# A change to a kernel

A Trainium2 kernel in raw Bass. Each change is traced through the code before it is run; then its result is given, and at the end why.

## The inputs

The reference program's inputs, by name, type and shape:

~~~text
x: float32 [2, 1024, 256]
ctx_1024: float32 [2, 64, 256]
g_xattn: float32 [1]
g_ffn: float32 [1]
L0_xattn_Wq: float32 [256, 16, 64]
L0_xattn_bq: float32 [16, 64]
L0_xattn_Wk: float32 [256, 16, 64]
L0_xattn_bk: float32 [16, 64]
L0_xattn_Wv: float32 [256, 16, 64]
L0_xattn_bv: float32 [16, 64]
L0_xattn_Wo: float32 [16, 64, 256]
L0_xattn_bo: float32 [256]
L0_ffn_W_gate_router: float32 [256, 8]
L0_ffn_expert_bias: float32 [8]
L0_ffn_Wg: float32 [8, 256, 192]
L0_ffn_Wu: float32 [8, 256, 192]
L0_ffn_Wd: float32 [8, 192, 256]
L0_ffn_Wg_s: float32 [256, 192]
L0_ffn_Wu_s: float32 [256, 192]
L0_ffn_Wd_s: float32 [192, 256]
~~~

## The kernel

This version passes the check below. Parts that the changes do not touch are left out, as marked.

~~~python
from contextlib import ExitStack
import concourse.bass as bass
from concourse import mybir
F32 = mybir.dt.float32
F32R = mybir.dt.float32r
I32 = mybir.dt.int32
U32 = mybir.dt.uint32
ALU = mybir.AluOpType
ACT = mybir.ActivationFunctionType
AX_X = mybir.AxisListType.X
P = 128
B, SEQ, D = 2, 1024, 256
KV = 64
H, DH = 16, 64
HP = H // 2
HK = H * KV
KC = D // P
E, F = 8, 192
FH = F // 2
TOKENS = B * SEQ
T = TOKENS // P
TB = SEQ // P
TOPK = 2
SLOT_TILES = (TOKENS * TOPK + E * (P - 1)) // P
Q = SLOT_TILES + 1
RING = 4
TURNS = 2
# ... lines 28 to 35 stand in the diff
ROUTE_EPS = 1e-20
FAR = 8192.0
BIG = 3.0e38
def flamingo_layer(nc, x, ctx_kv, g_xattn, g_ffn, Wq, bq, Wk, bk, Wv, bv, Wo, bo,
                   W_router, expert_bias, Wg, Wu, Wd, Wg_s, Wu_s, Wd_s, out):
    stack = ExitStack()
    with stack:
        def sb(name, shape, dt=F32):
            return stack.enter_context(nc.sbuf_tensor(name, shape, dt))
        def sem(name):
            return stack.enter_context(nc.semaphore(name))
# ... lines 47 to 55 left out
        q_sum = sb("q_sum", [P, HP])
# ... lines 57 to 64 stand in the diff
        gates = sb("gates", [P, 2])
        tgate = sb("tgate", [P, 2])
        half_tgf = sb("half_tgf", [P, 1])
# ... lines 68 to 83 left out
        pT_lo = sb("pT_lo", [P, HP, P], F32R)
# ... lines 85 to 90 left out
        silu_first = sb("silu_first", [P, 1])
        rstd2 = sb("rstd2", [P, 1])
        shift2 = sb("shift2", [P, 1])
        xn2 = sb("xn2", [P, KEEP, ROW])
        xn2T_hi = [sb(f"xn2T_hi{q}", [P, KC, P], F32R) for q in range(2)]
        xn2T_lo = [sb(f"xn2T_lo{q}", [P, KC, P], F32R) for q in range(2)]
        tanh_g = sb("tanh_g", [P, F])
# ... lines 98 to 105 stand in the diff
        upper_f = late_hid[:, 0, 0:P]
        upper = sb("upper", [P, P], F32R)
        ones_r = sb("ones_r", [P, P], F32R)
        before = sb("before", [P, E, E])
# ... lines 110 to 117 left out
        mask = sb("mask", [P, T, E], F32R)
        carry = sb("carry", [P, E], F32R)
# ... lines 120 to 130 left out
        tile_off = sb("tile_off", [1, Q])
# ... lines 132 to 138 stand in the diff
        xg = [probs[:, RING * D + k * ROW:RING * D + (k + 1) * ROW] for k in range(RING - 1)]
        xg.append(pT_hi[:, :, :].rearrange("p c s -> p (c s)")[:, 0:ROW].bitcast(F32))
# ... lines 141 to 154 left out
        raw_ds = fb("raw_ds", [FH, 2, D])
# ... lines 156 to 163 left out
        bank = [stack.enter_context(nc.psum_tensor(f"bank{i}", [P, 512], F32)) for i in range(2, 8)]
        scores_ps = stack.enter_context(nc.psum_tensor("scores_ps", [P, HK], F32))
# ... lines 166 to 168 left out
        rank_at, count_ps = route[:, 0:4 * E], route[:, 32:32 + E]
# ... lines 170 to 172 left out
        lhT_ps = pT_ps
        late_ps = [scores_ps[:, 0:512], scores_ps[:, 512:1024], att_ps]
# ... lines 175 to 178 left out
        rows_dram = nc.dram_tensor("rows_dram", [(PAD_TILE + 1) * P, ROW], F32, kind="Internal").ap()
# ... lines 180 to 190 left out
        const_route = sem("const_route")
# ... lines 192 to 195 left out
        rank_ps_done = sem("rank_ps_done")
# ... lines 197 to 202 stand in the diff
        pads_put = sem("pads_put")
# ... lines 204 to 208 left out
        gathered = [sem(f"gathered{k}") for k in range(RING)]
        scattered = [sem(f"scattered{k}") for k in range(RING)]
# ... lines 211 to 217 left out
        ehT_hi_done = sem("ehT_hi_done")
# ... lines 219 to 225 stand in the diff
        plane1_added = sem("plane1_added")
        late_read = sem("late_read")
# ... lines 228 to 244 left out
        wsh_hi_done = sem("wsh_hi_done")
        wsh_done = sem("wsh_done")
# ... lines 247 to 274 left out
        tanh_done = sem("tanh_done")
# ... lines 276 to 283 stand in the diff
        w_hi_done = sem("w_hi_done")
# ... lines 285 to 287 left out
        GC = HP // NG
        FOLD_JOBS = HP // 2
        B_BANKS = [bank[i] for i in (0, 1, 2, 4, 5)]
# ... lines 291 to 294 left out
        def expert_loop(eng, step):
            turns = (SLOT_TILES - 5 - 2 * RING) // (TURNS * RING)
# ... lines 297 to 315 left out
        def after(eng, s, n):
            if not isinstance(n, int) or n > 0:
                eng.wait_ge(s, n)
        def store(eng, c):
            b, t = c // (TB // 2), 2 * c % TB
            eng.dma_start(out[b, t * P:(t + 2) * P, :].rearrange("(t p) d -> p t d", p=P),
                          x_sb[:, 2 * c:2 * c + 2, :]).then_inc(out_stored, 16)
# ... lines 323 to 335 stand in the diff
            sp.dma_start(ctx_sb[:, :], ctx_kv.rearrange("b s d -> (b s) d")).then_inc(ld_ctx, 16)
# ... lines 337 to 352 left out
            sp.dma_start(raw_sh[:, :, 2 * F:], W_router.rearrange("(k p) e -> p k e", p=P)).then_inc(ld_sh, 16)
            sp.dma_start(raw_ds[:, :, :], Wd_s.rearrange("(k p) d -> p k d", p=FH)).then_inc(ld_sh, 16)
            sp.dma_start(x_sb[:, TB:T, :], x[1].rearrange("(t p) d -> p t d", p=P)).then_inc(ld_x[1], 16)
            sp.wait_ge(B_done, HP)
            sp.wait_ge(wsh_done, 2)
            for e in range(E):
                q = e % 2
                after(sp, w_lo_done, e - 1)
                for half, W in enumerate((Wg, Wu)):
# ... lines 362 to 364 left out
            sp.dma_start(rows_dram[PAD_TILE * P:(PAD_TILE + 1) * P, :], pad_rows[:, :]).then_inc(pads_put, 16)
            for n in range(4):
                if n < 2:
                    sp.wait_ge(w_lo_done, E - 1 + n)
                else:
# ... lines 370 to 376 stand in the diff
            for r in range(KEEP):
                sp.wait_ge(rows_put[r], 16 * TOPK * T // KEEP)
            sp.wait_ge(pads_put, 16 * (E + 1))
            def expert_step(j, k, i):
                n = j + RING
                if k % RING == 0 and in_tiles(n):
                    sp.load(src_regs, tile_src[0:1, bass.ds(n, RING)])
                    sources[:] = [sp.snap(r, min_val=0, max_val=PAD_TILE * P) for r in src_regs]
                if in_tiles(n):
# ... lines 386 to 394 stand in the diff
                sp.wait_ge(scattered[r], 16 * len(range(r, SLOT_TILES, RING)))
            sp.wait_ge(late_added, NB)
# ... lines 397 to 400 left out
        def _(pool):
# ... lines 402 to 407 left out
            nc.gpsimd.affine_select(out=ident[:, :], in_=ident[:, :], compare_op=ALU.not_equal, fill=1.0,
                                    base=0, pattern=[[-1, P]], channel_multiplier=1).then_inc(const_step, 1)
# ... lines 410 to 414 left out
            nc.gpsimd.iota(iota_e[:, :], [[1, E]], base=0, channel_multiplier=0,
                           allow_small_or_imprecise_dtypes=True).then_inc(const_route, 1)
            nc.gpsimd.iota(base_tiles[:, :], [[REGION, E]], base=0, channel_multiplier=0,
                           allow_small_or_imprecise_dtypes=True).then_inc(const_route, 1)
            nc.gpsimd.iota(iota_q[:, :], [[1, Q]], base=0, channel_multiplier=0,
                           allow_small_or_imprecise_dtypes=True).then_inc(const_route, 1)
            nc.gpsimd.memset(xn2[:, :, D:ROW], 0.0).then_inc(pad_ready, 1)
            nc.gpsimd.memset(pad_rows[:, :], 0.0).then_inc(pad_ready, 1)
            pool.wait_ge(pad_ready, 2)
            nc.gpsimd.iota(pair_row[:, :], [[TOPK * P, T]], base=0, channel_multiplier=TOPK,
                           allow_small_or_imprecise_dtypes=True).then_inc(const_route, 1)
# ... lines 426 to 435 stand in the diff
                ts = slice(b * TB, (b + 1) * TB)
                pool.wait_ge(mv1_done, (b + 1) * TB)
                nc.gpsimd.tensor_scalar(ve1[:, ts], mv1[:, ts, 1], LN_EPS, None, ALU.add).then_inc(ln1_step, 1)
# ... lines 439 to 441 left out
                nc.gpsimd.tensor_tensor(shift1[:, ts], mv1[:, ts, 0], rstd1[:, ts], ALU.mult).then_inc(ln1_step, 1)
                pool.wait_ge(ln1_step, 4 * b + 3)
                nc.gpsimd.tensor_scalar(shift1[:, ts], shift1[:, ts], -1.0, 1.0, ALU.mult, ALU.add).then_inc(ln1_step, 1)
# ... lines 445 to 454 left out
            def put_batch(b, part=slice(None)):
                pool.wait_ge(slot_done, b + 1)
                pool.wait_ge(payload_done, b + 1)
                for t in list(range(*BATCHES[b]))[part]:
                    put_rows(t)
# ... lines 460 to 468 left out
            def step(t, q):
# ... lines 470 to 500 left out
                if t == 13:
                    put_batch(2, slice(2, 3))
                if t == 14:
                    put_batch(3, slice(0, 1))
                if t == 15:
# ... lines 506 to 513 stand in the diff
            def expert_step(j, k, i):
                s = j - 2
                ks = (k - 2) % RING
                if in_tiles(s):
                    pool.wait_ge(ycopy_done, s + 1)
                    pool.sem_inc(pool_held, 1)
                    nc.gpsimd.indirect_dma_start(routed_dram[:, :], bass.IndirectOffsetOnAxis(ap=sct_idx[(k - 2) % (2 * RING)][:, 0:1], axis=0),
                                                 y_sb[ks][:, :], None, bounds_check=TOPK * TOKENS - 1,
                                                 oob_is_err=False).then_inc(scattered[ks], 16)
                if isinstance(j, int) and 0 <= j < NB // 2:
# ... lines 524 to 532 stand in the diff
            nc.scalar.activation(tgate[:, :], gates[:, :], ACT.Tanh).then_inc(gates_done, 1)
            act.wait_ge(gates_done, 1)
            nc.scalar.activation(half_tgf[:, :], tgate[:, 1:2], ACT.Copy, scale=0.5).then_inc(gates_done, 1)
            for j in range(HP // 2):
                act.wait_ge(q_beta_done, j + 1)
                for c in (2 * j, 2 * j + 1):
                    nc.scalar.activation(WqT[:, c, :], bank[j][:, (c % 2) * D:(c % 2 + 1) * D], ACT.Identity,
                                         scale=DH ** -0.5, bias=q_beta[:, c:c + 1]).then_inc(wqT_done, 1)
            for kc in range(KC):
                for j in range(FOLD_JOBS):
                    n = kc * FOLD_JOBS + j
                    act.wait_ge(A_ps, n + 1)
                    nc.scalar.activation(fold_cols(A_hi[:, :, kc, :], j), fold_ps(n), ACT.Copy).then_inc(A_hi_done, 1)
            act.wait_ge(ln1_step, 4)
            def B_high(pairs):
                for c in pairs:
                    act.wait_ge(B_ps, c + 1)
                    nc.scalar.activation(B_hi[:, :, c, :], B_BANKS[c % 5][:, :].rearrange("p (b d) -> p b d", b=B),
                                         ACT.Copy, scale=tgate[:, 0:1]).then_inc(B_hi_done, 1)
            def between(t):
# ... lines 553 to 561 stand in the diff
            def gates_of_shared(v):
                act.wait_ge(h_done, v + 1)
                nc.scalar.activation(exp_neg[:, v, :], h_ps[:, 2 * F:2 * F + E], ACT.Exp,
                                     scale=-1.0).then_inc(logit_done, 1)
                after(act, gact_done, v)
                nc.scalar.activation(tanh_g[:, :], h_ps[:, 0:F], ACT.Tanh, scale=0.5).then_inc(tanh_done, 1)
            def second_norm(w):
# ... lines 569 to 571 left out
                nc.scalar.activation(xn2[:, w % KEEP, 0:D], x_sb[:, w, :], ACT.Identity,
                                     scale=rstd2[:, 0:1], bias=shift2[:, 0:1]).then_inc(xn2_done, 1)
            def high_xn2(w, q):
                act.wait_ge(x2T_done, w + 1)
# ... lines 576 to 586 stand in the diff
                scores_first = t < 2
# ... lines 588 to 624 left out
                if 2 + E <= t < 6 + E:
# ... lines 626 to 629 left out
                    nc.scalar.activation(Wd_hi[:, 4 * n:4 * n + 4, :], raw_d[n % 2][:, :, :], ACT.Copy).then_inc(wd_hi_done, 1)
            token_loop(step, between)
            def late_copy(z):
                act.wait_ge(late_done, z + 1)
# ... lines 634 to 654 stand in the diff
                if in_tiles(n):
                    act.wait_ge(gT_done, n + 1)
                    after(act, eh_done, n - 1)
                    nc.scalar.activation(xnT_hi[(k + 1) % 2][:, :, :], gT_ps[(k + 1) % 2][:, 0:D].rearrange("p (k s) -> p k s", k=KC),
                                         ACT.Copy).then_inc(gT_hi_done, 1)
                if in_tiles(j):
                    act.wait_ge(eh_done, j + 1)
                    after(act, ehid_done, j)
                    nc.scalar.activation(gate_act[:, :], eh_ps[k % 2][:, 0:F], ACT.Silu).then_inc(esilu_done, 1)
                if in_tiles(d):
                    act.wait_ge(ehT_done, d + 1)
# ... lines 666 to 675 stand in the diff
        @block.vector
        def _(dve):
            dve.wait_ge(ctxT_ps, 1)
            nc.vector.tensor_copy(ctxT[:, :, :], bank[0][:, 0:KC * P].rearrange("p (k s) -> p k s", k=KC)).then_inc(ctxT_done, 1)
            nc.vector.tensor_scalar(bias_cols[:, 0:HP], bank[0][:, 256:256 + HP], DH ** -0.5 / D, None, ALU.mult).then_inc(ctxT_done, 1)
# ... lines 681 to 713 left out
            def finish_v():
                dve.wait_ge(zeroed, 3)
                for g in range(NG):
                    dve.wait_ge(kv_ps, NG + g + 1)
                    pairs = slice(g * GC, (g + 1) * GC)
                    for p in range(2):
                        rows = slice(64 * p, 64 * p + 64)
                        nc.vector.tensor_tensor(vT[rows, pairs, :, 64 * p:64 * p + 64],
                                                bank[4 + g][rows, :].rearrange("q (c b k) -> q c b k", b=B, k=KV),
                                                bias_cols[rows, 2 * HP + g * GC:2 * HP + (g + 1) * GC].unsqueeze(2).unsqueeze(3)
                                                .to_broadcast([64, GC, B, KV]), ALU.add).then_inc(kv_done, 1)
            def B_low(pairs):
                for c in pairs:
                    dve.wait_ge(B_hi_done, c + 1)
                    nc.vector.scalar_tensor_tensor(out=B_lo[:, :, c, :],
                                                   in0=B_BANKS[c % 5][:, :].rearrange("p (b d) -> p b d", b=B),
                                                   scalar=tgate[:, 0:1], in1=B_hi[:, :, c, :].bitcast(F32),
                                                   op0=ALU.mult, op1=ALU.subtract).then_inc(B_done, 1)
            def shared_low():
# ... lines 733 to 741 stand in the diff
            def chain(ins):
                steps[0] += 1
                ins.then_inc(route_step, 1)
                dve.wait_ge(route_step, steps[0])
            def choose(b):
                a, z = BATCHES[b]
                g = z - a
                part = score_at[:, 0:g * E].rearrange("p (t e) -> p t e", e=E)
                first = e_at[:, 0:g * TOPK].rearrange("p (t k) -> p t k", k=TOPK)
                dve.wait_ge(logit_done, z)
                chain(nc.vector.tensor_scalar(part, exp_neg[:, a:z, :], 1.0, None, ALU.add))
                chain(nc.vector.reciprocal(part, part))
                chain(nc.vector.tensor_tensor(choice[:, 0:g, :], part,
                                              expert_b[:, :].unsqueeze(1).to_broadcast([P, g, E]), ALU.add))
                for t in range(g):
                    largest = nc.vector.max(top[:, t, :], choice[:, t, :])
                chain(largest)
                for t in range(g):
                    index = nc.vector.max_index(top_e[:, t, :], top[:, t, :], choice[:, t, :])
                chain(index)
                nc.vector.tensor_tensor(first[:, :, 0], top_e[:, 0:g, 0], top_e[:, 0:g, 1], ALU.min)
                chain(nc.vector.tensor_tensor(first[:, :, 1], top_e[:, 0:g, 0], top_e[:, 0:g, 1], ALU.max))
                chain(nc.vector.tensor_tensor(hot[:, a:z, :, :], iota_e[:, :].unsqueeze(1).unsqueeze(1).to_broadcast([P, g, TOPK, E]),
                                              first.unsqueeze(3).to_broadcast([P, g, TOPK, E]), ALU.is_equal))
                r = a % KEEP
                n = min(g, KEEP - r)
                after(dve, rows_put[(z - 1) % KEEP], 16 * TOPK * ((z - 1) // KEEP))
                put = nc.vector.tensor_copy(xn2[:, r:r + n, D:D + TOPK], first[:, 0:n, :])
                if n < g:
                    put = nc.vector.tensor_copy(xn2[:, 0:g - n, D:D + TOPK], first[:, n:g, :])
                put.then_inc(payload_done, 1)
                with nc.allow_low_precision(reason="sums of zeros and ones"):
# ... lines 774 to 780 stand in the diff
                g = z - a
                rank = rank_at[:, 0:g * E].rearrange("p (t e) -> p t e", e=E)
                dve.wait_ge(rank_ps_done, b + 1)
                chain(nc.vector.tensor_tensor(hot_val[:, a:z, :, :], hot[:, a:z, :, :],
                                              rank.unsqueeze(2).to_broadcast([P, g, TOPK, E]), ALU.mult))
                with nc.allow_low_precision(reason="row numbers, whole and under 2 ** 15"):
                    nc.vector.tensor_reduce(slot_i[:, a:z, :], hot_val[:, a:z, :, :], AX_X, ALU.add).then_inc(slot_done, 1)
                if last:
                    return
                dve.wait_ge(mask_done, b + 1)
                chain(nc.vector.tensor_reduce(part_ps, mask[:, a:z, :].bitcast(F32).rearrange("p t e -> p e t"), AX_X, ALU.add))
# ... lines 792 to 797 stand in the diff
                chain(nc.vector.tensor_tensor(tiles_ps, ctiles_ps, base_tiles[:, :], ALU.subtract))
                chain(nc.vector.tensor_tensor(start_prod[:, :, :], before[:, :, :],
# ... lines 800 to 806 stand in the diff
                chain(nc.vector.tensor_tensor(tile_gap[:, :, :], cmp_ps[0:1, :, :],
                                              gap[0:1, :].unsqueeze(1).to_broadcast([1, Q, E]), ALU.mult))
                chain(nc.vector.tensor_reduce(tile_off[:, :], tile_gap[:, :, :], AX_X, ALU.add))
                chain(nc.vector.tensor_tensor(tile_off[:, :], tile_off[:, :], iota_q[0:1, :], ALU.add))
                nc.vector.tensor_scalar(tile_src[:, :], tile_off[:, :], float(PAD_TILE), float(P), ALU.min,
                                        ALU.mult).then_inc(tile_src_done, 1)
                chain(nc.vector.tensor_reduce(tile_e[:, :], cmp_ps, AX_X, ALU.add))
# ... lines 814 to 819 stand in the diff
                                               op0=ALU.add, op1=ALU.mult).then_inc(gact_done, 1)
                dve.wait_ge(gact_done, v + 1)
                nc.vector.tensor_tensor(late_hid[:, v, :], gate_act[:, :], h_ps[:, F:2 * F], ALU.mult).then_inc(hid_done, 1)
            def low_xn2(w, q):
# ... lines 824 to 835 stand in the diff
                dve.wait_ge(xn_done, t + 1)
                nc.vector.tensor_tensor(x_sb[:, t, :], att_ps[:, 0:D], x_sb[:, t, :], ALU.add).then_inc(x2_done, 1)
                dve.wait_ge(x2_done, t + 1)
                after(dve, mv2_done, t)
# ... lines 840 to 843 left out
            def step(t, q):
# ... lines 845 to 861 left out
                if inside(m):
                    dve.wait_ge(exp_done, m + 1)
                    after(dve, inv_done, m)
                    nc.vector.tensor_reduce(row_sum[:, :], prob[1 - q][:, :].rearrange("p (h k) -> p h k", k=KV),
                                            AX_X, ALU.add).then_inc(sum_done, 1)
                    dve.wait_ge(sum_done, m + 1)
                    after(dve, norm_done, m)
                    nc.vector.reciprocal(row_inv[:, :], row_sum[:, :]).then_inc(inv_done, 1)
                if t == -1:
                    B_low(range(HP // 2, HP))
# ... lines 872 to 877 stand in the diff
                    dve.wait_ge(scores_done, u + 1)
                    after(dve, sub_done, u)
# ... lines 880 to 882 left out
                if inside(u):
                    dve.wait_ge(max_done, u + 1)
                    after(dve, pT_done, 2 * t + 2)
                    nc.vector.tensor_tensor(prob[q][:, :].rearrange("p (h k) -> p h k", k=KV), sc,
                                            row_max[:, :].unsqueeze(2).to_broadcast([P, H, KV]),
                                            ALU.subtract).then_inc(sub_done, 1)
                for b, (_, z) in enumerate(BATCHES):
                    if z + 1 == t:
# ... lines 891 to 916 stand in the diff
            def pick():
                chain(nc.vector.tensor_tensor(hot_val[:, :, :, :], hot[:, :, :, :],
                                              score[:, :, :].unsqueeze(2).to_broadcast([P, T, TOPK, E]), ALU.mult))
# ... lines 920 to 927 left out
            def expert_step(j, k, i):
# ... lines 929 to 950 left out
                if in_tiles(c):
                    dve.wait_ge(ey_done, c + 1)
                    after(dve, scattered[kc], 16 * ring_turn(j, k, i, -2))
                    nc.vector.tensor_copy(y_sb[kc][:, :], ey_ps[k % 2][:, 0:D]).then_inc(ycopy_done, 1)
                if in_tiles(d):
                    dve.wait_ge(ehT_hi_done, d + 1)
                    nc.vector.tensor_tensor(hT_lo[:, :, :], ehT_ps[kx][0:FH, 0:2 * P].rearrange("p (k s) -> p k s", k=2),
                                            hT_hi[:, :, :].bitcast(F32), ALU.subtract).then_inc(ehT_lo_done, 1)
            expert_loop(dve, expert_step)
# ... lines 960 to 981 stand in the diff
        def _(pe):
# ... lines 983 to 988 left out
            def project(W_sb, loaded):
                for g in range(NG):
                    pe.wait_ge(*loaded[g])
                    for c in range(g * GC, (g + 1) * GC):
                        for k in range(KC):
                            mm = nc.tensor.matmul(bank[4 + g][:, (c % GC) * P:(c % GC + 1) * P],
# ... lines 995 to 1021 left out
            def fold_v():
                pe.wait_ge(kv_done, 4 * NG)
                for c in range(HP):
                    after(pe, B_done, c - 4)
                    for b in range(B):
# ... lines 1027 to 1029 left out
                        mm = nc.tensor.matmul(B_BANKS[c % 5][:, b * D:(b + 1) * D], vT[:, c, b, :], Wo_sb[:, c, :],
                                              start=(c > 0), stop=True)
                    mm.then_inc(B_ps, 1)
            def between(t):
                if t == 0:
                    pe.wait_ge(B_done, HP)
                if t == 2:
                    pe.wait_ge(wsh_done, 2)
                if t == 2:
                    pe.wait_ge(upper_done, 1)
            def split_product(out_ap, a_hi, a_lo, b_hi, b_lo, first, last):
                nc.tensor.matmul(out_ap, a_hi, b_hi, start=first, stop=False)
                nc.tensor.matmul(out_ap, a_hi, b_lo, start=False, stop=False)
                return nc.tensor.matmul(out_ap, a_lo, b_hi, start=False, stop=last)
            def shared_up(v, q):
                pe.wait_ge(x2T_lo_done, v + 1)
                after(pe, hid_done, v)
                after(pe, logit_done, v)
                for k in range(KC):
                    mm = split_product(h_ps[:, 0:2 * F + E], xn2T_hi[q][:, k, :], xn2T_lo[q][:, k, :],
                                       Wsh_hi[:, k, :], Wsh_lo[:, k, :], k == 0, k == KC - 1)
# ... lines 1051 to 1067 stand in the diff
                pe.wait_ge(mask_done, b + 1)
                pe.wait_ge(carry_done, b + 1)
                nc.tensor.matmul(rank_at[:, 0:g * E], upper[:, :], mask[:, a:z, :].rearrange("p t e -> p (t e)"),
                                 start=True, stop=False, skip_group_check=True)
                for n in range(1, g):
                    nc.tensor.matmul(rank_at[:, n * E:g * E], ones_r[:, :], mask[:, a:z - n, :].rearrange("p t e -> p (t e)"),
                                     start=False, stop=False, skip_group_check=True)
                nc.tensor.matmul(rank_at[:, 0:g * E], ones_r[:, :], carry[:, :].unsqueeze(1).to_broadcast([P, g, E]),
                                 start=False, stop=True, skip_group_check=True).then_inc(rank_ps_done, 1)
            def transpose_xn2(w):
                pe.wait_ge(xn2_done, w + 1)
                pe.wait_ge(xT_lo_done, min(w + 4, T))
                for k in range(KC):
                    mm = nc.tensor.transpose(xT_ps[:, k * P:(k + 1) * P], xn2[:, w % KEEP, k * P:(k + 1) * P], ident[:, :])
# ... lines 1082 to 1092 left out
            def step(t, q):
                u, v, w = t + 2, t - 2, t - 1
                if inside(u):
# ... lines 1096 to 1098 left out
                    for k in range(KC):
                        mm = nc.tensor.transpose(xT_ps[:, k * P:(k + 1) * P], xn[q][:, k * P:(k + 1) * P], ident[:, :])
# ... lines 1101 to 1103 left out
                if inside(t):
                    pe.wait_ge(norm_done, t + 1)
                    for h in range(2):
                        after(pe, pT_lo_done, 2 * t - 1 + h)
                        for c in range(4):
                            mm = nc.tensor.transpose(pT_ps[h][:, c * P:(c + 1) * P],
                                                     prob[q][:, (4 * h + c) * P:(4 * h + c + 1) * P], ident[:, :])
                        mm.then_inc(pT_done, 1)
# ... lines 1112 to 1117 stand in the diff
                    pe.wait_ge(xT_lo_done, u + 1)
                    after(pe, sub_done, u)
                    b = u // TB
                    for half in range(2):
                        cols = slice(half * 512, half * 512 + 512)
                        acc = scores_ps[:, cols]
                        for k in range(KC):
                            mm = split_product(acc, xnT_hi[q][:, k, :], xnT_lo[q][:, k, :],
# ... lines 1126 to 1133 left out
            shared_up(T - 2, T % 2)
            pe.wait_ge(pT_lo_done, 2 * T)
            late_transpose(0)
# ... lines 1137 to 1153 stand in the diff
            late_down(NB - 1)
# ... lines 1155 to 1157 left out
            pe.wait_ge(late_read, NB)
# ... lines 1159 to 1223 left out
~~~

## The check

Each version is built for the chip and then run in the instruction-level simulator with its race detector on. The run must end, and the outputs must be finite and agree with the reference within bounds. A version can fail by a data race, a semaphore race, a deadlock, NaN or inf, wrong values, a read of memory that it has not written, or a refusal by the build. The simulator fills memory that was never written with NaN and refuses most reads of bytes that still belong to an earlier tile.

## Change 1, to the kernel above

~~~diff
--- before.py
+++ after.py
@@ -28,8 +28,10 @@
 ROW = D + 4
 REGION = T + 1
 PAD_TILE = E * REGION
-BATCHES = [(0, 4), (4, 7), (7, 10), (10, 12), (12, 14), (14, 16)]
-NB = 12
+BATCHES = [(0, 4), (4, 7), (7, 10), (10, 12), (12, 14), (14, 15), (15, 16)]
+COUNTED = 3
+PAD_ROWS = T - BATCHES[COUNTED][1] + 1
+NB = 11
 PLANE = 4
 KEEP = 8
 LN_EPS = 1e-5
@@ -57,8 +59,8 @@
         q_beta = sb("q_beta", [P, HP])
         Wsh_hi = sb("Wsh_hi", [P, KC, 2 * F + E], F32R)
         Wsh_lo = sb("Wsh_lo", [P, KC, 2 * F + E], F32R)
-        Wds_hi = sb("Wds_hi", [FH, 2, D], F32R)
-        Wds_lo = sb("Wds_lo", [FH, 2, D], F32R)
+        Wds = sb("Wds", [FH, 2, D])
+        lhT = [sb(f"lhT{q}", [FH, 2, P]) for q in range(2)]
         ident = sb("ident", [P, P])
         bo_row = sb("bo_row", [1, D])
         half_row = sb("half_row", [1, P])
@@ -98,8 +100,7 @@
         gate_act = sb("gate_act", [P, F])
         hid = sb("hid", [P, F])
         late_hid = sb("late_hid", [P, T, F])
-        lhT_hi, lhT_lo = [[pT_lo[0:FH, 4 * q + 2 * n:4 * q + 2 * n + 2, :] for q in range(2)] for n in range(2)]
-        hT_hi, hT_lo = lhT_hi[0], lhT_lo[0]
+        hT_hi, hT_lo = [pT_lo[0:FH, 2 * n:2 * n + 2, :] for n in range(2)]
         iota_e = sb("iota_e", [P, E])
         iota_q = sb("iota_q", [P, Q])
         base_tiles = sb("base_tiles", [P, E])
@@ -132,7 +133,8 @@
         tile_src = sb("tile_src", [1, Q], I32)
         tile_row = sb("tile_row", [1, RING + Q + RING], I32)
         pad_row = sb("pad_row", [1, E], I32)
-        low_tiles = sb("low_tiles", [1, 1], I32)
+        low_turns = sb("low_turns", [1, RING], I32)
+        ring_ahead = sb("ring_ahead", [1, RING])
         pad_rows = sb("pad_rows", [P, ROW])
         sct_idx = [sb(f"sct_idx{k}", [P, 1], I32) for k in range(2 * RING)]
         y_sb = [probs[:, k * D:(k + 1) * D] for k in range(RING)]
@@ -197,6 +199,7 @@
         slot_done = sem("slot_done")
         carry_done = sem("carry_done")
         count_ps_done = sem("count_ps_done")
+        pads_ps_done = sem("pads_ps_done")
         pad_row_done = sem("pad_row_done")
         pad_ready = sem("pad_ready")
         rows_put = [sem(f"rows_put{r}") for r in range(KEEP)]
@@ -219,7 +222,7 @@
         ehT_lo_done = sem("ehT_lo_done")
         ey_done = sem("ey_done")
         ycopy_done = sem("ycopy_done")
-        low_tiles_done = sem("low_tiles_done")
+        low_turns_done = sem("low_turns_done")
         plane0_loaded = [sem(f"plane0_loaded{c}") for c in range(T // PLANE)]
         plane1_loaded = [sem(f"plane1_loaded{c}") for c in range(CHUNKS)]
         plane0_added = sem("plane0_added")
@@ -276,8 +279,7 @@
         gact_done = sem("gact_done")
         hid_done = sem("hid_done")
         lhT_ps_done = sem("lhT_ps_done")
-        lhT_hi_done = sem("lhT_hi_done")
-        lhT_lo_done = sem("lhT_lo_done")
+        lhT_done = sem("lhT_done")
         late_done = sem("late_done")
         late_added = sem("late_added")
         raw_loaded = [sem("raw_loaded0"), sem("raw_loaded1")]
@@ -323,13 +325,14 @@
         def load_plane(eng, k, t, n, loaded):
             rows = routed_dram[t * TOPK * P:(t + n) * TOPK * P, :].rearrange("(t p k) d -> p t k d", p=P, k=TOPK)
             eng.dma_start(plane[k][:, t:t + n, :], rows[:, :, k, :]).then_inc(loaded, 16)
-        def put_pads(eng, part):
-            regs = [eng.alloc_register(f"pad{r}") for r in range(E // 2)]
+        def put_pads(eng):
+            regs = [eng.alloc_register(f"pad{r}") for r in range(E)]
             eng.wait_ge(pad_row_done, 1)
-            eng.load(regs, pad_row[0:1, part * E // 2:(part + 1) * E // 2])
+            eng.load(regs, pad_row[0:1, :])
             for r in regs:
-                at = eng.snap(r, min_val=0, max_val=(PAD_TILE - 1) * P)
-                eng.dma_start(rows_dram[bass.ds(at, P), :], pad_rows[:, :]).then_inc(pads_put, 16)
+                at = eng.snap(r, min_val=0, max_val=(PAD_TILE - PAD_ROWS) * P)
+                eng.dma_start(rows_dram[bass.ds(at, PAD_ROWS * P), :].rearrange("(p r) d -> p r d", r=PAD_ROWS),
+                              pad_rows[:, :].unsqueeze(1).to_broadcast([P, PAD_ROWS, ROW])).then_inc(pads_put, 16)
         block = stack.enter_context(nc.Block())
         @block.sync
         def _(sp):
@@ -370,7 +373,7 @@
                     sp.wait_ge(wd_lo_done, n - 1)
                 sp.dma_start(raw_d[n % 2][:, :, :],
                              Wd[2 * n:2 * n + 2].rearrange("e (k p) d -> p (e k) d", p=FH)).then_inc(ld_d[n % 2], 16)
-            put_pads(sp, 0)
+            put_pads(sp)
             src_regs = [sp.alloc_register(f"src{r}") for r in range(RING)]
             sources = []
             sp.wait_ge(tile_src_done, 1)
@@ -386,9 +389,10 @@
                     after(sp, sct_idx_done, j + 1)
                     sp.dma_start(xg[k % RING][:, :], rows_dram[bass.ds(sources[k % RING], P), :]).then_inc(gathered[k % RING], 16)
             expert_loop(sp, expert_step)
-            sp.wait_ge(low_tiles_done, 1)
-            low_rows = sp.value_load(low_tiles[0:1, 0:1], min_val=TOKENS // P + RING, max_val=SLOT_TILES + RING)
-            sp.wait_ge(ycopy_done, low_rows)
+            sp.wait_ge(low_turns_done, 1)
+            for r in range(RING):
+                turns = sp.value_load(low_turns[0:1, r:r + 1], min_val=16 * (TOKENS // P // RING), max_val=16 * (SLOT_TILES // RING + 1))
+                sp.wait_ge(scattered[r], turns)
             for c in range(T // PLANE):
                 load_plane(sp, 0, c * PLANE, PLANE, plane0_loaded[c])
             for r in range(RING):
@@ -426,10 +430,12 @@
             nc.gpsimd.memset(pad_rows[:, D + TOPK:D + TOPK + 1], FAR).then_inc(pad_ready, 1)
             nc.gpsimd.iota(before[:, :, :], [[-1, E], [1, E]], base=0, channel_multiplier=0,
                            allow_small_or_imprecise_dtypes=True).then_inc(const_route, 1)
+            nc.gpsimd.iota(ring_ahead[:, :], [[-1, RING]], base=RING - 1, channel_multiplier=0,
+                           allow_small_or_imprecise_dtypes=True).then_inc(const_route, 1)
             nc.gpsimd.memset(tile_row[:, :], 0).then_inc(const_route, 1)
             nc.gpsimd.memset(ones_r[:, :].bitcast(F32), 1.0).then_inc(const_route, 1)
             nc.gpsimd.memset(upper_f, 1.0).then_inc(const_route, 1)
-            pool.wait_ge(const_route, 8)
+            pool.wait_ge(const_route, 9)
             nc.gpsimd.affine_select(out=upper_f, in_=upper_f, compare_op=ALU.is_gt, fill=0.0,
                                     base=0, pattern=[[1, P]], channel_multiplier=-1).then_inc(const_route, 1)
             def norm_factors(b):
@@ -506,8 +512,10 @@
                     put_batch(3, slice(1, 2))
             token_loop(step, between)
             second_norm(T - 1)
+            pool.wait_ge(pads_put, 16 * (E + 1))
             put_batch(4)
             put_batch(5)
+            put_batch(6)
             def late_add(z):
                 pool.wait_ge(late_read, z + 1)
                 nc.gpsimd.tensor_tensor(x_sb[:, z, :], late_out[:, z, :], x_sb[:, z, :], ALU.add).then_inc(late_added, 1)
@@ -524,9 +532,6 @@
                     late_add(2 * j)
                     late_add(2 * j + 1)
             expert_loop(pool, expert_step)
-            for s in range(SLOT_TILES - RING, SLOT_TILES):
-                pool.wait_ge(scattered[s % RING], 16 * (s // RING + 1))
-                pool.sem_inc(ycopy_done, 1)
         @block.scalar
         def _(act):
             act.wait_ge(ld_misc, 64)
@@ -553,9 +558,9 @@
                 if t == -2:
                     act.wait_ge(ld_sh, 64)
                     nc.scalar.activation(Wsh_hi[:, :, :], raw_sh[:, :, :], ACT.Copy).then_inc(wsh_hi_done, 1)
-                    nc.scalar.activation(Wds_hi[:, :, :], raw_ds[:, :, :], ACT.Copy, scale=half_tgf[0:FH, 0:1]).then_inc(wsh_hi_done, 1)
+                    nc.scalar.activation(Wds[:, :, :], raw_ds[:, :, :], ACT.Copy, scale=half_tgf[0:FH, 0:1]).then_inc(wsh_hi_done, 1)
                 if t == 0:
-                    act.wait_ge(const_route, 9)
+                    act.wait_ge(const_route, 10)
                     nc.scalar.activation(upper[:, :], upper_f, ACT.Copy).then_inc(upper_done, 1)
                 if t == 3:
                     act.wait_ge(ln1_step, 8)
@@ -576,11 +581,11 @@
                 after(act, h_done, w - 1)
                 nc.scalar.activation(xn2T_hi[q][:, :, :], xT_ps[:, 0:D].rearrange("p (k s) -> p k s", k=KC),
                                      ACT.Copy).then_inc(x2T_hi_done, 1)
-            def late_high(z):
+            def late_hidden(z):
                 act.wait_ge(lhT_ps_done, z + 1)
                 after(act, late_done, z - 1)
-                nc.scalar.activation(lhT_hi[z % 2][:, :, :], lhT_ps[z % 2][0:FH, 0:2 * P].rearrange("p (k s) -> p k s", k=2),
-                                     ACT.Copy).then_inc(lhT_hi_done, 1)
+                nc.scalar.activation(lhT[z % 2][:, :, :], lhT_ps[z % 2][0:FH, 0:2 * P].rearrange("p (k s) -> p k s", k=2),
+                                     ACT.Copy).then_inc(lhT_done, 1)
             def step(t, q):
                 u, v, m, w, n = t + 2, t - 2, t + 1, t - 1, t + 3
                 folding = t == -1
@@ -634,21 +639,15 @@
                 nc.scalar.activation(late_out[:, z, :], late_ps[z % 3][:, 0:D], ACT.Copy).then_inc(late_read, 1)
             gates_of_shared(T - 2)
             second_norm(T - 1)
-            late_high(0)
+            late_hidden(0)
             high_xn2(T - 1, (T - 1) % 2)
-            late_high(1)
-            late_high(2)
+            late_hidden(1)
             late_copy(0)
             gates_of_shared(T - 1)
-            late_high(3)
-            late_copy(1)
-            late_high(4)
-            late_copy(2)
-            put_pads(act, 1)
-            for z in range(5, NB):
-                late_high(z)
-                late_copy(z - 2)
-            late_copy(NB - 2)
+            nc.scalar.activation(silu_first[:, :], half_tgf[:, :], ACT.Silu)
+            for z in range(2, NB):
+                late_hidden(z)
+                late_copy(z - 1)
             late_copy(NB - 1)
             def expert_step(j, k, i):
                 n, d = j + 1, j - 1
@@ -666,10 +665,9 @@
                     after(act, ey_done, d)
                     nc.scalar.activation(hT_hi[:, :, :], ehT_ps[(k + 1) % 2][0:FH, 0:2 * P].rearrange("p (k s) -> p k s", k=2),
                                          ACT.Copy).then_inc(ehT_hi_done, 1)
-            nc.scalar.activation(silu_first[:, :], half_tgf[:, :], ACT.Silu)
             expert_loop(act, expert_step)
             for z in range(NB, T):
-                late_high(z)
+                late_hidden(z)
             for c in range(T // 2):
                 act.wait_ge(plane1_added, 2 * (c + 1))
                 store(act, c)
@@ -733,9 +731,6 @@
                 dve.wait_ge(wsh_hi_done, 1)
                 nc.vector.tensor_tensor(Wsh_lo[:, :, :], raw_sh[:, :, :], Wsh_hi[:, :, :].bitcast(F32),
                                         ALU.subtract).then_inc(wsh_done, 1)
-                dve.wait_ge(wsh_hi_done, 2)
-                nc.vector.scalar_tensor_tensor(out=Wds_lo[:, :, :], in0=raw_ds[:, :, :], scalar=half_tgf[0:FH, 0:1],
-                                               in1=Wds_hi[:, :, :].bitcast(F32), op0=ALU.mult, op1=ALU.subtract).then_inc(wsh_done, 1)
             dve.wait_ge(gates_done, 2)
             dve.wait_ge(const_step, 5)
             steps = [0]
@@ -774,7 +769,7 @@
                     nc.vector.tensor_reduce(mask[:, a:z, :], hot[:, a:z, :, :].rearrange("p t k e -> p t e k"),
                                             AX_X, ALU.add).then_inc(mask_done, 1)
             def pad_rows_at():
-                dve.wait_ge(count_ps_done, 1)
+                dve.wait_ge(pads_ps_done, 1)
                 nc.vector.tensor_copy(pad_row[:, :], count_ps[0:1, :]).then_inc(pad_row_done, 1)
             def place(b, last=False):
                 a, z = BATCHES[b]
@@ -792,6 +787,7 @@
                 nc.vector.tensor_tensor(carry[:, :], part_ps, carry[:, :].bitcast(F32), ALU.add).then_inc(carry_done, 1)
                 dve.wait_ge(carry_done, b + 2)
             def tables():
+                dve.wait_ge(count_ps_done, 1)
                 chain(nc.vector.tensor_scalar(count_i[:, :], count_ps, float(P - 1), None, ALU.add))
                 chain(nc.vector.tensor_scalar(count_i[:, :], count_i[:, :], P.bit_length() - 1, None, ALU.logical_shift_right))
                 chain(nc.vector.tensor_copy(ctiles_ps, count_i[:, :]))
@@ -800,7 +796,6 @@
                                               tiles_ps.unsqueeze(1).to_broadcast([P, E, E]), ALU.mult))
                 chain(nc.vector.tensor_reduce(start_f[:, :], start_prod[:, :, :], AX_X, ALU.add))
                 chain(nc.vector.tensor_tensor(end_ps, tiles_ps, start_f[:, :], ALU.add))
-                nc.vector.tensor_scalar(low_tiles[:, :], start_f[0:1, E - 1:E], float(RING), None, ALU.add).then_inc(low_tiles_done, 1)
                 nc.vector.tensor_scalar(gap[:, :], tiles_ps, -1.0, float(REGION), ALU.mult, ALU.add)
                 chain(nc.vector.tensor_tensor(cmp_ps, iota_q[:, :].unsqueeze(2).to_broadcast([P, Q, E]),
                                               end_ps.unsqueeze(1).to_broadcast([P, Q, E]), ALU.is_ge))
@@ -814,6 +809,9 @@
                 chain(nc.vector.tensor_scalar(tile_e[:, :], tile_e[:, :], float(E - 1), None, ALU.min))
                 nc.vector.tensor_scalar(tile_row[:, RING:RING + Q], tile_e[0:1, :], float(KC), None,
                                         ALU.mult).then_inc(tile_row_done, 1)
+                chain(nc.vector.tensor_scalar(low_turns[:, :], ring_ahead[:, :], start_f[0:1, E - 1:E], None, ALU.add))
+                nc.vector.tensor_scalar(low_turns[:, :], low_turns[:, :], RING.bit_length() - 1, 4, ALU.logical_shift_right,
+                                        ALU.logical_shift_left).then_inc(low_turns_done, 1)
             def hidden(v):
                 dve.wait_ge(tanh_done, v + 1)
                 nc.vector.scalar_tensor_tensor(out=gate_act[:, :], in0=tanh_g[:, :], scalar=1.0, in1=h_ps[:, 0:F],
@@ -824,12 +822,9 @@
                 dve.wait_ge(x2T_hi_done, w + 1)
                 nc.vector.tensor_tensor(xn2T_lo[q][:, :, :], xT_ps[:, 0:D].rearrange("p (k s) -> p k s", k=KC),
                                         xn2T_hi[q][:, :, :].bitcast(F32), ALU.subtract).then_inc(x2T_lo_done, 1)
-            def late_low(z):
-                dve.wait_ge(lhT_hi_done, z + 1)
-                nc.vector.tensor_tensor(lhT_lo[z % 2][:, :, :], lhT_ps[z % 2][0:FH, 0:2 * P].rearrange("p (k s) -> p k s", k=2),
-                                        lhT_hi[z % 2][:, :, :].bitcast(F32), ALU.subtract).then_inc(lhT_lo_done, 1)
             def late_add(z):
                 dve.wait_ge(late_done, z + 1)
+                dve.wait_ge(plane0_added, z + 1)
                 nc.vector.tensor_tensor(x_sb[:, z, :], late_ps[z % 3][:, 0:D], x_sb[:, z, :], ALU.add).then_inc(late_read, 1)
             def second_norm(t):
                 dve.wait_ge(att_done, t + 1)
@@ -872,6 +867,8 @@
                 for b, (_, z) in enumerate(BATCHES):
                     if z + 2 == t:
                         place(b)
+                        if b == COUNTED:
+                            pad_rows_at()
                 if inside(v):
                     hidden(v)
                 if inside(u):
@@ -891,26 +888,21 @@
                         choose(b)
                 if inside(t):
                     second_norm(t)
-            dve.wait_ge(const_route, 9)
+            dve.wait_ge(const_route, 10)
             dve.wait_ge(ld_misc, 64)
             chain(nc.vector.tensor_scalar(before[:, :, :], before[:, :, :], 0.0, None, ALU.is_lt))
             nc.vector.tensor_copy(carry[:, :], base_tiles[:, :]).then_inc(carry_done, 1)
             dve.wait_ge(carry_done, 1)
             token_loop(step)
             place(4)
+            choose(5)
             hidden(T - 2)
-            late_low(0)
             low_xn2(T - 1, (T - 1) % 2)
-            late_low(1)
-            late_low(2)
-            choose(5)
-            late_low(3)
-            pad_rows_at()
-            place(5, last=True)
+            place(5)
+            choose(6)
+            place(6, last=True)
             tables()
             hidden(T - 1)
-            for z in range(4, NB):
-                late_low(z)
             def scores_again():
                 chain(nc.vector.tensor_scalar(score[:, :, :], exp_neg[:, :, :], 1.0, None, ALU.add))
                 chain(nc.vector.reciprocal(score[:, :, :], score[:, :, :]))
@@ -960,22 +952,19 @@
             def add_low(c):
                 dve.wait_ge(plane0_loaded[c], 16)
                 for t in range(c * PLANE, (c + 1) * PLANE):
-                    dve.wait_ge(late_read, max(T - RING, t + 1))
                     nc.vector.scalar_tensor_tensor(out=x_sb[:, t, :], in0=plane[0][:, t, :], scalar=weight[:, t, 0:1],
                                                    in1=x_sb[:, t, :], op0=ALU.mult, op1=ALU.add).then_inc(plane0_added, 1)
             dve.wait_ge(late_added, NB)
+            for c in range(T // PLANE):
+                add_low(c)
             for z in range(NB, T):
-                late_low(z)
-                if z < NB + T // PLANE - 1:
-                    add_low(z - NB)
-                if z > NB:
-                    late_add(z - 1)
-            late_add(T - 1)
-            add_low(T // PLANE - 1)
+                late_add(z)
             for c in range(CHUNKS):
                 dve.wait_ge(plane1_loaded[c], 16)
                 for t in (2 * c, 2 * c + 1):
                     dve.wait_ge(plane0_added, t + 1)
+                    if t >= NB:
+                        dve.wait_ge(late_read, t + 1)
                     nc.vector.scalar_tensor_tensor(out=x_sb[:, t, :], in0=plane[1][:, t, :], scalar=weight[:, t, 1:2],
                                                    in1=x_sb[:, t, :], op0=ALU.mult, op1=ALU.add).then_inc(plane1_added, 1)
         @block.tensor
@@ -1051,17 +1040,21 @@
                 mm.then_inc(h_done, 1)
             def late_transpose(z):
                 pe.wait_ge(hid_done, z + 1)
-                after(pe, lhT_lo_done, z - 1)
+                after(pe, lhT_done, z - 1)
                 for k in range(2):
                     mm = nc.tensor.transpose(lhT_ps[z % 2][0:FH, k * P:(k + 1) * P], late_hid[:, z, k * FH:(k + 1) * FH], ident[:, :])
                 mm.then_inc(lhT_ps_done, 1)
             def late_down(z):
-                pe.wait_ge(lhT_lo_done, z + 1)
+                pe.wait_ge(lhT_done, z + 1)
                 after(pe, late_read, z - 2)
                 for k in range(2):
-                    mm = split_product(late_ps[z % 3][:, 0:D], lhT_hi[z % 2][:, k, :], lhT_lo[z % 2][:, k, :],
-                                       Wds_hi[:, k, :], Wds_lo[:, k, :], k == 0, k == 1)
+                    mm = nc.tensor.matmul(late_ps[z % 3][:, 0:D], lhT[z % 2][:, k, :], Wds[:, k, :], start=(k == 0), stop=(k == 1))
                 mm.then_inc(late_done, 1)
+            def count(tiles, done):
+                mm = nc.tensor.matmul(count_ps, ones_r[:, :], carry[:, :], start=True, stop=False)
+                for t in tiles:
+                    mm = nc.tensor.matmul(count_ps, ones_r[:, :], mask[:, t, :], start=False, stop=t == tiles[-1])
+                mm.then_inc(done, 1)
             def rank(b):
                 a, z = BATCHES[b]
                 g = z - a
@@ -1112,6 +1105,8 @@
                 for b, (_, z) in enumerate(BATCHES):
                     if z + 2 == t:
                         rank(b)
+                        if b == COUNTED:
+                            count(range(*BATCHES[b]), pads_ps_done)
                 if inside(v):
                     shared_up(v, q)
                 if inside(u):
@@ -1137,17 +1132,15 @@
             late_transpose(1)
             transpose_xn2(T - 1)
             late_down(0)
+            rank(5)
+            shared_up(T - 1, (T - 1) % 2)
             late_transpose(2)
-            shared_up(T - 1, (T - 1) % 2)
             late_down(1)
             pe.wait_ge(x2_done, T)
             late_transpose(3)
             late_down(2)
-            rank(5)
-            nc.tensor.matmul(count_ps, ones_r[:, :], carry[:, :], start=True, stop=False)
-            for t in range(*BATCHES[5]):
-                mm = nc.tensor.matmul(count_ps, ones_r[:, :], mask[:, t, :], start=False, stop=t == T - 1)
-            mm.then_inc(count_ps_done, 1)
+            rank(6)
+            count(range(*BATCHES[6]), count_ps_done)
             for z in range(4, NB):
                 late_transpose(z)
                 late_down(z - 1)
~~~

### Trace

1. The diff, in order.
 - Constants: seven `BATCHES`, the last two one tile each; `COUNTED = 3`; `PAD_ROWS = 16 - 12 + 1 = 5`; `NB = 11`.
 - SBUF: `Wds` and `lhT` become plain F32, and the high/low pairs go. `low_turns` [1,4] I32 and `ring_ahead` [1,4] are new; `low_tiles` goes.
 - Semaphores: `pads_ps_done`, `low_turns_done` and `lhT_done` replace or join older ones.
 - SP: `put_pads` writes five tiles per expert for all eight experts. The wait before plane 0 moves from `ycopy_done` to `scattered[r]`.
 - Pool: the `ring_ahead` iota is added and the `const_route` totals become 9 and 10. `pads_put` is waited before `put_batch(4)`, and `put_batch(6)` is added. The final `ycopy_done` increments go.
 - ACT: `late_hidden`, and a new tail order.
 - DVE: `late_low` and `Wds_lo` go. `pad_rows_at` now follows `place(3)`, and `tables` waits `count_ps_done`. The `low_turns` ops, the tail order and the `add_low`/`late_add` order change.
 - PE: single F32 matmuls in `late_down`; `count(...)` after `rank(3)` and after `rank(6)`.

2. Semaphore order at the tail: does the new order deadlock? `carry_done` is 1 at the start and b+2 after `place(b)`. `rank(5)` waits `mask_done` 6 (from `choose(5)`) and `carry_done` 6 (from `place(4)`). `choose(5)` waits `logit_done` 15, from `gates_of_shared(14)`. DVE then runs `hidden(14)`, `low_xn2(15)` and `place(5)`, which waits `rank_ps_done` 6. PE runs `late_down(0)` (needs `lhT_done` 1), `rank(5)`, then `shared_up(15)`, which needs `x2T_lo_done` 16, `hid_done` 15 and `logit_done` 15. All of these come from earlier DVE or ACT entries. `choose(6)` waits `logit_done` 16, which follows `shared_up(15)`. `rank(6)` waits `mask_done` 7 and `carry_done` 7. The call to `rank(4)` after the loop is not printed. The printed waits show no cycle.

3. ACT against PE for the late tiles. `late_hidden(1)` needs `late_transpose(1)`; `late_copy(0)` needs `late_down(0)`; then comes `gates_of_shared(15)`. For z=2, `late_hidden(2)` needs `late_transpose(2)`, which waits `lhT_done` 1, and `late_copy(1)` needs `late_down(1)`, which waits `lhT_done` 2. For z=4, `late_transpose(4)` waits `lhT_done` 3. `lhT[z % 2]` is rewritten only after `late_done` z-1, so `late_down(z-2)` has read it. `after(act, late_done, z - 1)` closes the reuse.

4. Pads. `count_ps` at `COUNTED` is meant to be the carry through tile 9 plus the masks of tiles 10 and 11, giving row `17e*128 + n`, with n at most 12*128. Five tiles more end at `17(e+1)*128`, so the next expert's region is untouched. The greatest start is (119+12)*128 = 131*128, which is the `max_val`. Batches 4 to 6 write into the padded rows only after `pool.wait_ge(pads_put, 16 * (E + 1))`: eight pads plus the pad tile. This closes if the count is right.

5. `low_turns`: `(start + 3 - r) >> 2 << 4` is 16*ceil((start-r)/4). For start 16 and r 3 that is 64, the `min_val`; for start 39 and r 0 it is 160, against a maximum of 16*(39//4+1) = 160. `ring_ahead` is written before DVE's `wait_ge(const_route, 10)`. The first op is chained, so the second reads finished bytes.

6. `x_sb` in the final stage: pool adds tiles 0 to 10 before `late_added` 11. DVE runs `add_low`, then `late_add(z)` behind `plane0_added`, then plane 1 behind `late_read` for t >= 11. This closes.

7. `count` at t=14. After `rank(3)` PE issues `nc.tensor.matmul(count_ps, ones_r[:, :], carry[:, :], start=True, stop=False)`, then two mask matmuls. The only increment is on the last one: `mm.then_inc(done, 1)`, on `pads_ps_done`. `rank_ps_done` reached 4 earlier, on `rank(3)`'s own last matmul. What keeps DVE from changing `carry` while that first count matmul reads it?
 DVE runs `place(b)` and only then `pad_rows_at()`. `place(3)` waits `rank_ps_done` 4, multiplies, reduces into `slot_i`, waits `mask_done` 4 (its own), reduces to `part_ps`, and issues `nc.vector.tensor_tensor(carry[:, :], part_ps, carry[:, :].bitcast(F32), ALU.add)`. The chained waits are on `route_step`, DVE's own counter. `dve.wait_ge(pads_ps_done, 1)` comes after that write. `rank_ps_done` 4 covers PE only through the end of `rank(3)`. PE's read of `carry` in `count` and DVE's write of `carry` therefore have no edge between them. If DVE won, batch 3 would be counted twice.

8. The same pair in PSUM. `rank_at, count_ps = route[:, 0:4 * E], route[:, 32:32 + E]` are columns of one `route` tensor, together 40 fp32 or 160 bytes wide; its placement line is not printed. If these columns share a bank, `place(3)` reads `rank_at` on all 128 partitions once `rank_ps_done` is 4, while PE may be writing `count_ps` there. The Trainium skill's PSUM page says that a TensorE write and a VectorE read of one bank and quadrant at once collide, even on disjoint columns. The old tail called `pad_rows_at()` before `place(5, last=True)`, so `count_ps_done` ordered that read behind the count; the new order drops that cover. `place(6, last=True)` repeats it: `count(range(*BATCHES[6]), count_ps_done)` runs beside its rank read, and `tables` waits only afterwards. With `last=True`, `carry` is not rewritten there.

9. Could another wait supply the edge? `place` is printed whole. In the DVE step, `place(b)` sits directly before `pad_rows_at()`, and any earlier wait on that pass cannot follow a count that PE issues after `rank(3)`. PE's later `carry_done` waits order PE behind DVE, the wrong direction. Nothing closes it.

10. Remaining operands. `Wds` and `lhT` are both F32 in one matmul, K=96 partitions, 256 columns, within a bank. `Wds` is written at t=-2; PE's wait `wsh_done` no longer covers it, but `late_hidden(0)` comes later on ACT, whose queue is strict FIFO by the Trainium skill, and `lhT_done` reaches PE. Whether the detector takes that as an order for `Wds` is not settled here; it would be a race at worst and is met later.

11. Weighing. Deadlock, pad addresses, register bounds and the final adds close. The unordered `carry` read and write at t=14 exists on every schedule, and the PSUM bank access beside it is likely too. Both are met in the token loop before any output is compared. The forecast is a data race, first around `count` after `rank(3)` against `place(3)`.

Verdict before the run: it fails with a data race (chance of passing: 7 in 100).

### Result

The version deadlocked.

~~~text
DeadlockException: Deadlock detected!
simulate(): machine quiescent with 10 timeline(s) still parked — deadlock:
  The program has branches, so an instruction said to be still to come may never run.
  Core 0: SP is stuck at I-74 (DMACopy, kernel.py:365): wsh_done (Sem193) is 1 and must be >= 2. Everything found on this core that adds to it has run; DVE I-1908 (TensorTensor, kernel.py:732) is the last in program order.
  Core 0: PE is stuck at I-3355 (EventSemaphore, just before kernel.py:1093): wsh_done (Sem193) is 1 and must be >= 2. Everything found on this core that adds to it has run; DVE I-1908 (TensorTensor, kernel.py:732) is the last in program order.
  Core 0: DVE is stuck at I-1962 (TensorTensor, kernel.py:844): xT_hi_done (Sem199) is 4 and must be >= 5. ACT I-1099 (Activation, kernel.py:601) would add 1, but comes 1 instruction after I-1098, where ACT is stuck; 11 more instructions would add to it.
  Core 0: PL is stuck at I-527 (TensorTensor, kernel.py:482): inv_done (Sem206) is 3 and must be >= 4. DVE I-1972 (Reciprocal, kernel.py:864) would add 1, but comes 6 instructions after I-1962, where DVE is stuck; 12 more instructions would add to it.
  Core 0: ACT is stuck at I-1098 (EventSe
~~~

## Trying a fix

SP (I-74) and PE (I-3355) want wsh_done 2 and it stays 1; the DVE, PL and printed ACT lines are queued behind. The message is cut after "ACT I-1098 (EventSe". The change deleted the Wds_lo operation, shared_low's second increment, but kept sp.wait_ge(wsh_done, 2) and PE's wait at t == 2. Only Wsh_lo adds 1. Lowering to 1 alone drops the count that stood behind ACT's raw_ds read and Wds write, which are wsh_hi_done 2. Both waits therefore need wsh_done 1 and, to keep that cover in a wait of its own, wsh_hi_done 2. The change lost another order, per steps 7 and 8: place(3) may rewrite carry while count reads it. Calling pad_rows_at() first puts pads_ps_done before that write and the rank read; moving DVE's count_ps_done wait before place(6, last=True) restores the tail's order.

~~~diff
--- before.py
+++ after.py
@@ -358,5 +358,6 @@
             sp.dma_start(x_sb[:, TB:T, :], x[1].rearrange("(t p) d -> p t d", p=P)).then_inc(ld_x[1], 16)
             sp.wait_ge(B_done, HP)
-            sp.wait_ge(wsh_done, 2)
+            sp.wait_ge(wsh_done, 1)
+            sp.wait_ge(wsh_hi_done, 2)
             for e in range(E):
                 q = e % 2
@@ -788,5 +789,4 @@
                 dve.wait_ge(carry_done, b + 2)
             def tables():
-                dve.wait_ge(count_ps_done, 1)
                 chain(nc.vector.tensor_scalar(count_i[:, :], count_ps, float(P - 1), None, ALU.add))
                 chain(nc.vector.tensor_scalar(count_i[:, :], count_i[:, :], P.bit_length() - 1, None, ALU.logical_shift_right))
@@ -867,7 +867,7 @@
                 for b, (_, z) in enumerate(BATCHES):
                     if z + 2 == t:
-                        place(b)
                         if b == COUNTED:
                             pad_rows_at()
+                        place(b)
                 if inside(v):
                     hidden(v)
@@ -901,4 +901,5 @@
             place(5)
             choose(6)
+            dve.wait_ge(count_ps_done, 1)
             place(6, last=True)
             tables()
@@ -1024,5 +1025,6 @@
                     pe.wait_ge(B_done, HP)
                 if t == 2:
-                    pe.wait_ge(wsh_done, 2)
+                    pe.wait_ge(wsh_done, 1)
+                    pe.wait_ge(wsh_hi_done, 2)
                 if t == 2:
                     pe.wait_ge(upper_done, 1)
~~~

Both new targets equal the printed increments: one on wsh_done, two on wsh_hi_done. PE issues each count directly after its rank and needs nothing from the place call now held back, so no cycle appears. No memory is added. The main risk is a later fault that the early stop hid: the left-out scheduling around pads_put, the final PE lines, or the new low_turns and final additions. The printed orders close there, so passing is somewhat likelier than not. Chance of passing: 66 in 100.

The patched version deadlocked.

~~~text
DeadlockException: Deadlock detected!
simulate(): machine quiescent with 13 timeline(s) still parked — deadlock:
  The program has branches, so an instruction said to be still to come may never run.
  Core 0: DVE is stuck at I-3014 (EventSemaphore, just before kernel.py:956): late_added (Sem228) is 10 and must be >= 11. Everything found on this core that adds to it has run; PL I-876 (TensorTensor, kernel.py:522) is the last in program order.
  Core 0: SP is stuck at I-448 (DMACopy, kernel.py:327): late_added (Sem228) is 10 and must be >= 11. Everything found on this core that adds to it has run; PL I-876 (TensorTensor, kernel.py:522) is the last in program order.
[cut]
~~~

### A second try, on top of the first

The first fault is gone: the run passes the wsh_done waits and the token loop and stops at the end, on a fault the first one hid. DVE (I-3014) and SP (I-448) both want late_added 11, which stays 10; PL I-876 is its last increment. The change set NB from 12 to 11. Pool's expert_step adds two late tiles for 0 <= j < NB // 2, now 11 // 2 = 5 values of j, so 2 * 5 = 10 tiles; late_add(10) is never issued, while both waiters ask for NB. Lowering the waits would leave tile 10 without its shared-expert sum. The repair must issue tile 10 once: let j reach (NB + 1) // 2 - 1 = 5, as before the change, and stop the pair at NB.

~~~diff
--- before.py
+++ after.py
@@ -530,7 +530,7 @@
                                                  y_sb[ks][:, :], None, bounds_check=TOPK * TOKENS - 1,
                                                  oob_is_err=False).then_inc(scattered[ks], 16)
-                if isinstance(j, int) and 0 <= j < NB // 2:
-                    late_add(2 * j)
-                    late_add(2 * j + 1)
+                if isinstance(j, int) and 0 <= j < (NB + 1) // 2:
+                    for z in range(2 * j, min(2 * j + 2, NB)):
+                        late_add(z)
             expert_loop(pool, expert_step)
         @block.scalar
~~~

Pool now issues late_add for tiles 0 to 10 once each, so late_added reaches 11. At j = 5 it waits late_read 11, which ACT supplies before its expert loop; j = 5 was a plain integer when NB was 12. No memory or semaphore is added. What remains is the part not yet run: the plane additions, the end of the five late tiles in partly left-out PE lines, and the stores. Their printed waits close, so passing is likely. Chance of passing: 80 in 100.

The patched version passed the check.

The patched version passed, so `wsh_done` and `late_added` both reach what is asked; it was not run on a chip. The patch cures both faults and keeps the change. No run tested the `pad_rows_at()` and `count_ps_done` moves alone, so they are not proven; they give up DVE's overlap with `count`. "Both waits therefore need" is too strong: for PE, by step 10, ACT's order and `lhT_done` already put `Wds` before `late_down`; for SP, its `B_done` wait, behind DVE's `B_hi_done` waits, already puts ACT's `raw_ds` read before the loads. That the loads behind SP's wait write over `raw_ds` at all rests on lines that are left out.

## Why change 1 failed

The rule is plain from the code: a wait cannot exceed the sum of its increments. Before the change `shared_low` gave two increments, and the second came from an instruction that waited for `wsh_hi_done` 2, so one count covered both readers of the raw weights.

The second fault follows the same rule. With an even `NB`, `2 * (NB // 2)` equals `NB`; with an odd one it is one tile short, so the last tile is never added and its waiters never pass.

A chip would hang too, since a semaphore one short leaves the engines waiting for ever; the Trainium skill's page on hangs lists unsatisfiable waits first among causes.

The trace in hindsight. Step 10 met the removed producer and wrote "PE's wait `wsh_done` no longer covers it", treating the wait as passable, without counting. Step 2 checked deadlock only at the tail, and step 11 declared that deadlock closes. Step 1 noted "`late_low` and `Wds_lo` go" but did not list the waits that depended on that increment.

Step 7's `carry` pair at t=14 looks real from the printed lines, but no run shows it: the first run stopped before it, and both tries had already put `pad_rows_at()` before `place(b)`, which orders it. Step 11's forecast of a data race as the first failure was wrong. Step 8's tail pair rests on a bank placement that is not printed; the `count_ps_done` wait before `place(6, last=True)` orders it either way.

Step 6 wrote "pool adds tiles 0 to 10 before `late_added` 11", yet the printed `0 <= j < NB // 2` with `NB` 11 gives tiles 0 to 9; step 11's statement that the final adds close is false for the same reason. The run of the first try showed that deadlock, and the patched version removes it.

To carry over. When a change deletes an instruction that carries an increment, recount that semaphore's remaining increments against every wait on it in all engines; when a constant such as `NB` changes parity, recount each loop that halves it.
